# Hidden layer of the mixed quads: row-major products on four column tiles, evacuated by ScalarE and transposed back on TensorE

A Trainium2 kernel in raw Bass, reviewed for correctness before it was run.

## The reference

~~~python
import numpy as np
import jax
import jax.numpy as jnp
def _softmax(x, axis=-1):
    return jax.nn.softmax(x, axis=axis)
def _gelu(x):
    return jax.nn.gelu(x, approximate=True)
def _silu(x):
    return jax.nn.silu(x)
def _sigmoid(x):
    return jax.nn.sigmoid(x)
def _layernorm(x, axis=-1, eps=1e-05):
    m = jnp.mean(x, axis=axis, keepdims=True)
    v = jnp.var(x, axis=axis, keepdims=True)
    return (x - m) / jnp.sqrt(v + eps)
def _scatter_add(tgt, idx, src, axis=0):
    return tgt.at[idx].add(src)
def _segment_sum(src, seg, n):
    return jax.ops.segment_sum(src, seg, n)
kernel_name = 'mk_flamingo_gated_d1_seqx_r4_9af99c'
def setup_inputs(seed: int=0):
    np.random.seed(seed)
    _w = jnp.asarray
    def _rec_inputs():
        import jax
        import jax.numpy as jnp
        _rk = jax.random.key(seed)
        x = -0.0003929 + 0.9999 * jax.random.normal(jax.random.fold_in(_rk, 1), (8, 256, 256), jnp.float32)
        _lenS = 256 - jax.random.randint(jax.random.fold_in(_rk, 7), (8,), 0, max(1, 256 // 4) + 1, jnp.int32)
        _lenS2 = 120 - jax.random.randint(jax.random.fold_in(_rk, 8), (8,), 0, max(1, 120 // 4) + 1, jnp.int32)
        _ctx_1024P = jax.random.normal(jax.random.fold_in(_rk, 11), (8, 16, 256), jnp.float32)
        _ctx_1024c = jax.random.dirichlet(jax.random.fold_in(_rk, 511), 0.3 * jnp.ones((16,), jnp.float32), (8, 120))
        _ctx_1024t = jnp.einsum('bsk,bkd->bsd', _ctx_1024c, _ctx_1024P)
        _ctx_1024t = _ctx_1024t * jax.lax.rsqrt(jnp.mean(jnp.square(_ctx_1024t)) + 1e-12) * 0.953939
        ctx_1024 = 2.81802e-05 + 1.00001 * (_ctx_1024t + 0.3 * jax.random.normal(jax.random.fold_in(_rk, 611), (8, 120, 256), jnp.float32))
        _g = jax.random.normal(jax.random.fold_in(_rk, 9001), (2, 1), jnp.float32)
        _g = jnp.sign(_g) * jnp.maximum(jnp.abs(_g), 1.0) + (_g == 0) * 1.0
        g_xattn = _g[0]
        g_ffn = _g[1]
        return (x, ctx_1024, g_xattn, g_ffn)
    x, ctx_1024, g_xattn, g_ffn = _rec_inputs()
    def _L0_xattn_setup():
        import jax, jax.numpy as jnp
        import numpy as np
        QUERY_DIM = 256
        HIDDEN_DIM = 256
        key = jax.random.key(seed)
        k1, k2, k3, k4 = jax.random.split(key, 4)
        query = jax.random.normal(k1, (8, 512, QUERY_DIM), dtype=jnp.float32)
        info = jax.random.normal(k2, (8, 512, HIDDEN_DIM), dtype=jnp.float32)
        bound = 1.0 / np.sqrt(QUERY_DIM)
        W = jax.random.uniform(k3, (HIDDEN_DIM, QUERY_DIM), jnp.float32, -bound, bound)
        b = jax.random.uniform(k4, (HIDDEN_DIM,), jnp.float32, -bound, bound)
        return {'query': query, 'info': info, 'W': W, 'b': b}
    _L0_xattn_all = _L0_xattn_setup()
    _L0_xattn_in = {k: v for k, v in _L0_xattn_all.items() if k in ('W', 'b')}
    del _L0_xattn_all
    def _L0_ffn_setup():
        import jax, jax.numpy as jnp
        import numpy as np
        N_HEADS = 4
        key = jax.random.key(seed)
        k1, k2, k3, k4 = jax.random.split(key, 4)
        dmodel, n_experts, expert_size = (256, 64, 128)
        B, S = (4, 512)
        x = jax.random.normal(k1, (B, S, dmodel), dtype=jnp.float32)
        expert_sel = jax.random.normal(k2, (n_experts, dmodel), dtype=jnp.float32) * dmodel ** (-0.5)
        keys = jax.random.normal(k3, (n_experts, dmodel, expert_size), dtype=jnp.float32) * dmodel ** (-0.5)
        values = jax.random.normal(k4, (n_experts, expert_size, dmodel), dtype=jnp.float32) * (n_experts * expert_size) ** (-0.5)
        return {'x': x, 'expert_sel': expert_sel, 'keys': keys, 'values': values}
    _L0_ffn_all = _L0_ffn_setup()
    _L0_ffn_in = {k: v for k, v in _L0_ffn_all.items() if k in ('expert_sel', 'keys', 'values')}
    del _L0_ffn_all
    return {'x': x, 'ctx_1024': ctx_1024, 'g_xattn': g_xattn, 'g_ffn': g_ffn, 'L0_xattn_W': _L0_xattn_in['W'], 'L0_xattn_b': _L0_xattn_in['b'], 'L0_ffn_expert_sel': _L0_ffn_in['expert_sel'], 'L0_ffn_keys': _L0_ffn_in['keys'], 'L0_ffn_values': _L0_ffn_in['values']}
def reference(x, ctx_1024, g_xattn, g_ffn, L0_xattn_W, L0_xattn_b, L0_ffn_expert_sel, L0_ffn_keys, L0_ffn_values):
    import jax
    import jax.numpy as jnp
    def _L0_xattn_ref(query, info, W, b):
        import jax, jax.numpy as jnp
        import numpy as np
        QUERY_DIM = 256
        HIDDEN_DIM = 256
        q = jnp.einsum('bsq,hq->bsh', query, W) + b
        scores = jax.nn.softmax(jnp.einsum('bsh,bmh->bsm', q, info), axis=-1)
        return jnp.einsum('bsm,bmh->bsh', scores, info)
    def _L0_ffn_ref(x, expert_sel, keys, values):
        import jax, jax.numpy as jnp
        import numpy as np
        N_HEADS = 4
        B, S, d = x.shape
        n_experts = keys.shape[0]
        xf = x.reshape(-1, d)
        N = xf.shape[0]
        logits = xf @ expert_sel.T
        sel = jax.nn.sigmoid(logits)
        sel_val, sel_idx = jax.lax.top_k(sel, N_HEADS)
        gates = jnp.zeros((N, n_experts), dtype=x.dtype)
        gates = gates.at[jnp.arange(N)[:, None], sel_idx].set(sel_val)
        h = jnp.einsum('nd,kde->nke', xf, keys)
        scores = jax.nn.relu(h) * gates[:, :, None]
        out = jnp.einsum('nke,kev->nv', scores, values)
        return out.reshape(B, S, -1)
    x = x + jnp.tanh(g_xattn[0]) * _L0_xattn_ref(_layernorm(x, axis=-1), ctx_1024, L0_xattn_W, L0_xattn_b)
    x = x + jnp.tanh(g_ffn[0]) * _L0_ffn_ref(_layernorm(x, axis=-1), L0_ffn_expert_sel, L0_ffn_keys, L0_ffn_values)
    return x
_drawn_inputs = setup_inputs
def setup_inputs(seed=0):
    import zlib
    import numpy as np
    out = dict(_drawn_inputs(seed))
    spreads = {}
    factors = {}
    for name, (base, spread) in spreads.items():
        noise = np.random.default_rng([zlib.crc32(name.encode()), seed]).standard_normal(out[name].shape)
        drawn = base * np.exp(spread * noise) if base else spread * noise
        out[name] = jnp.asarray(drawn.astype(out[name].dtype))
    for name, factor in factors.items():
        out[name] = (out[name] * factor).astype(out[name].dtype)
    return out
~~~

## The kernel before

This version passed the check below.

Parts that the change does not touch are left out, as marked.

~~~python
from contextlib import ExitStack
import concourse.bass as bass
from concourse import mybir
from concourse.bass import ds
F32 = mybir.dt.float32
BF16 = mybir.dt.bfloat16
I32 = mybir.dt.int32
U32 = mybir.dt.uint32
ALU = mybir.AluOpType
ACT = mybir.ActivationFunctionType
AX = mybir.AxisListType
P = 128
EPS = 1e-5
TABLES = "natural_log_exp_and_others"
class At:
    def __init__(self, offset, register=None, step=0):
        self.offset, self.register, self.step = offset, register, step
    def __add__(self, n):
        return At(self.offset + n, self.register, self.step)
    def __sub__(self, n):
        return self + -n
    @property
    def value(self):
        return self.offset if self.register is None else self.register * self.step + self.offset
    def div(self, n):
        return At(self.offset // n, self.register, self.step // n)
    def mod(self, n):
        return self.offset % n
def after(engine, semaphore, count, each=1):
    if not isinstance(count, At):
        count = At(count)
    if count.register is None and count.offset <= 0:
        return
    engine.wait_ge(semaphore, count.value * each)
def flamingo_block(nc, x, ctx, g_xattn, g_ffn, w_q, b_q, expert_sel, keys, values, out):
    B, S, D = x.shape
    M = ctx.shape[1]
    E = expert_sel.shape[0]
    F = keys.shape[2]
    K = 4
    N = B * S
    C = D // P
    T = N // P
    TB = S // P
    MS = M + E
    OS = D + E
    W = D + 1
    Q = 4
    H = P // Q
    PITCH = P + N
    NOWHERE = float(1 << 20)
    FR = 2
    FE = 16
    RB = 5
    R = 10
    ALONE = 40
    MIXED = "eeqeeqeeeqeeqeeqe" * 2
    GROUPS = 2
    TILES = ALONE + len(MIXED)
    QUADS = MIXED.count("q")
    GE, GQ = (MIXED.count(kind) // GROUPS for kind in "eq")
    V = 2
    REST = 25
    RING = 3
    PAIRS = R // 2
    UNITS = N * K // H - Q * Q
    SPARE = Q * (QUADS + REST * V)
    PAIR = 2 * M
    PT = 2 * TB
    ADDED = (1, 3, 6, 8, 10, 13)
    LATE = 24
    FREE_KEYS, FREE_VALUES = 56, (50, 61)
    LATE_LOADS = 5
    assert (D, M <= P, F, C, TB, E, N * K) == (2 * P, True, P, 2, 2, 64, 8192)
    assert R == PAIRS * V and TILES % 2 == 0 and REST % PAIRS == 0 and Q * (QUADS + REST * V) >= UNITS
    assert ALONE + MIXED.count("e") == E and E - LATE >= ALONE and ALONE % R == 0 and MIXED[:2] == "ee"
    assert MIXED == MIXED[:len(MIXED) // GROUPS] * GROUPS
    x_batches = x.rearrange("b (p s) d -> p b (s d)", p=P)
    out_tiles = out.rearrange("b (p s) d -> p b s d", p=P)
    x_slots = nc.dram_tensor("x_slots", [E * PITCH, W], F32).ap()
    slot_blocks = x_slots.rearrange("(e b r) w -> e b (r w)", e=E, r=FR)
    y_rows = nc.dram_tensor("y_rows", [N * K, D], F32).ap()
    y_tiles = y_rows.rearrange("(t p k) d -> p t (k d)", p=P, k=K)
    with ExitStack() as stack:
        def sb(name, shape, dt=F32):
            return stack.enter_context(nc.sbuf_tensor(name, shape, dt))
        def sem(name):
            return stack.enter_context(nc.semaphore(name))
        bank = stack.enter_context(nc.psum_tensor("bank", [P, 8, 512], F32))
# ... lines 90 to 98 left out
        padding = late_values[:, LATE * D - FR * W:LATE * D]
        assert C * B * MS + B * M <= (FREE_KEYS - E + LATE) * C * F and B * OS <= (FREE_VALUES[0] - E + LATE) * D
        assert (FREE_VALUES[1] - E + LATE) * D <= LATE * D - FR * W
        shared = sb("shared", [P, 2048])
        wq_sb = shared[:, 0:C * D].rearrange("p (c d) -> p c d", c=C)
        ctxT = shared[:, 512:512 + C * PAIR].rearrange("p (c m) -> p c m", c=C)
        statT = shared[0:2, 1024:1024 + 8 * P].rearrange("p (t n) -> p t n", t=8)
        hidT = shared[:, 0:2 * RING * P].rearrange("p (u n) -> p u n", u=2 * RING)
        routing = sb("routing", [P, Q * C * F])
        keys_now = [shared[:, 2 * RING * P:2 * RING * P + Q * C * F].rearrange("p (a f) -> p a f", a=Q),
                    routing[:].rearrange("p (a f) -> p a f", a=Q)]
        values_now = sb("values_now", [P, 2, Q, D])
# ... lines 111 to 122 left out
        gate_neg = sb("gate_neg", [P, 1])
        ident = sb("ident", [P, P])
        eps_col = sb("eps_col", [P, 1])
        ones_bf = sb("ones_bf", [P, P], BF16)
# ... lines 127 to 135 left out
        stats1 = sb("stats1", [P, T, 6])
        mv1 = sb("mv1", [P, T, 2])
        ln1 = sb("ln1", [P, T])
        rstd1 = sb("rstd1", [P, T])
        xT = sb("xT", [P, 2 * RING, D])
        top_dot = sb("top_dot", [P, T])
        neg_max = sb("neg_max", [P, T])
        probs = sb("probs", [P, 2, M])
        row_sum = sb("row_sum", [P, T])
        inv_sum = sb("inv_sum", [P, T])
        probsT = sb("probsT", [M, 2, P])
        stats2 = sb("stats2", [P, T, 6])
        mv2 = sb("mv2", [P, T, 2])
        ln2 = sb("ln2", [P, T])
        rstd2 = sb("rstd2", [P, T])
        top = sb("top", [P, T, 8])
        top_at = sb("top_at", [P, 2, 8], U32)
        chosen = sb("chosen", [P, 4, K, E], BF16)
        picked = routing[:, 0:2 * K * E].rearrange("p (t k e) -> p t k e", t=2, k=K)
        own_dot, logit, odds, score = (
            routing[:, (K + n) * 2 * E:(K + n + 1) * 2 * E].rearrange("p (t e) -> p t e", t=2) for n in range(4))
        pos_i = sb("pos_i", [P, T * K], I32)
        on_diag = sb("on_diag", [E, E])
        end_at = sb("end_at", [E, 1])
        count_i = sb("count_i", [E, 2], I32)
        units_f = sb("units_f", [E, 1])
        units_bf = sb("units_bf", [E, 1], BF16)
        unit_end = sb("unit_end", [E, 1])
        unit_start = sb("unit_start", [E, 1])
        lead = sb("lead", [E, 1])
        done = sb("done", [E, UNITS])
        unit_of = sb("unit_of", [E, UNITS])
        row_f = sb("row_f", [1, UNITS])
        alone_rows = sb("alone_rows", [1, ALONE], I32)
        mixed_rows = sb("mixed_rows", [1, GROUPS, GE + Q * GQ], I32)
        expert_of = sb("expert_of", [1, SPARE], I32)
        rest_rows = sb("rest_rows", [1, SPARE - Q * QUADS], I32)
        used_i = sb("used_i", [1, 2], I32)
        turns_i = sb("turns_i", [1, 1], I32)
        xg = rows[:, 0:R, :]
        y_sb = rows[:, R:2 * R, 0:D]
        xgT = xT
        yg = keys_sb[:].rearrange("p (t a) f -> p t (a f)", t=T)
        diag = values_sb[:].rearrange("p e d -> p (e d)")[:, 0:(len(ADDED) + 1) * K * P].rearrange(
            "p (t k n) -> p t k n", t=len(ADDED) + 1, k=K)
        pX, pPT, pO, rank_ps = bank[:, 0, 0:D], bank[0:M, 5, 0:P], bank[:, 6, 0:OS], bank[:, 4, 0:E]
        pS, pStat = bank[:, 2, 0:MS], bank[0:2, 3, 0:PT * P]
        ctx_ps = bank[:, 7, 0:C * PAIR]
        pBias, pCS = bank[0:2, 1, 0:PAIR], bank[0:M, 1, 256:256 + 2 * E]
        pSel, pBq = bank[:, 1, 256:256 + C * E], bank[:, 1, 0:C]
        def pT(i): return bank[:, i, :]
        def pH(i): return bank[:, (3, 6, 7)[i], 0:2 * P]
        def pY(i): return bank[:, 4 + i, :]
        def pSum(i): return bank[:, 6 + i, 0:D]
        end_ps, total_ps = bank[0:E, 5, 2 * UNITS:2 * UNITS + 1], bank[0:1, 5, 2 * UNITS + 4:2 * UNITS + 5]
        lead_ps, expert_ps = (bank[0:1, 5, n * UNITS:(n + 1) * UNITS] for n in (0, 1))
        ctx_in = [sem(f"ctx_in{i}") for i in range(B // 2)]
        x_in = [sem(f"x_in{i}") for i in range(B)]
        wq_in, bq_in, sel_in, g_in, weights_in = (sem(f"{n}_in") for n in ("wq", "bq", "sel", "g", "weights"))
        ident_ok, ident_zero, ones_ok, consts_ok, g_exp, g_own, tanh_ok = (
            sem(n) for n in ("ident_ok", "ident_zero", "ones_ok", "consts_ok", "g_exp", "g_own", "tanh_ok"))
        sel_own, sel_ok, sel_T, selT_ok, bq_T, wsum_ok, bq_ok = (
            sem(n) for n in ("sel_own", "sel_ok", "sel_T", "selT_ok", "bq_T", "wsum_ok", "bq_ok"))
        c_T, c_Tc, c_M, c_Mc, c_B, c_Bc, c_S, c_Sc = (
            sem(f"c_{n}") for n in ("T", "Tc", "M", "Mc", "B", "Bc", "S", "Sc"))
        a_stats, a_var, a_ln, a_std, a_rstd, a_st, a_stc = (
            sem(f"a_{n}") for n in ("stats", "var", "ln", "std", "rstd", "st", "stc"))
        a_T, a_Tc, a_S, a_dot, a_max, a_exp, a_PT, a_PTc, a_inv, a_O, a_x2 = (
            sem(f"a_{n}") for n in ("T", "Tc", "S", "dot", "max", "exp", "PT", "PTc", "inv", "O", "x2"))
        b_own, b_u, b_stats, b_var, b_ln, b_rstd, b_odds, b_score, b_top, b_at, b_hot = (
            sem(f"b_{n}") for n in ("own", "u", "stats", "var", "ln", "rstd", "odds", "score", "top", "at", "hot"))
        p_R, p_picked, p_pos, p_row, p_rows = (sem(f"p_{n}") for n in ("R", "picked", "pos", "row", "rows"))
        scattered = [sem(f"scattered{i}") for i in range(RB)]
        padding_ok, padded, late_in = sem("padding_ok"), sem("padded"), sem("late_in")
        r_count, r_own, r_first, r_units, r_end, r_unit, r_block, r_table, gates_ok = (
            sem(n) for n in ("r_count", "r_own", "r_first", "r_units", "r_end", "r_unit", "r_block", "r_table",
                             "gates_ok"))
        xg_in = [sem(f"xg_in{i}") for i in range(PAIRS)]
        e_T, e_Tc, e_H, e_h, e_Y, e_y, e_at, e_keys, e_values = (
            sem(f"e_{n}") for n in ("T", "Tc", "H", "h", "Y", "y", "at", "keys", "values"))
        y_out = [sem(f"y_out{i}") for i in range(PAIRS)]
        yg_in = [sem(f"yg_in{i}") for i in range(4)]
        experts_done, diag_ok, y_sum, y_added, y_mixed, out_done = (
            sem(n) for n in ("experts_done", "diag_ok", "y_sum", "y_added", "y_mixed", "out_done"))
        CONSTS = 11
        TABLE = 4
        block = stack.enter_context(nc.Block())
        def live(t):
            return 0 <= t < T
        own_tiles = [t for t in range(T) if t not in ADDED]
        in_pairs = [(t, u) for t, u in zip(own_tiles[0:-2:2], own_tiles[1:-2:2])]
        mixed_at = {t: 2 * K * (n + 1) for n, pair in enumerate(in_pairs) for t in pair}
        mixed_at |= {T - 2: 2 * K * (len(in_pairs) + 1), T - 1: 2 * K * (len(in_pairs) + 1) + K}
        units = [(0, 1), (1, 2)] + [(b, b + 2) for b in range(2, B, 2)]
        groups = [(0, 2), (2, 4)] + [(t, t + PT) for t in range(PT, T, PT)]
        def unit_of_batch(b):
            return next(n for n, (first, last) in enumerate(units) if first <= b < last)
        def group_of_tile(t):
            return next(n for n, (first, last) in enumerate(groups) if first <= t < last)
        CONTEXT_T = {1: 1, 4: 2, 8: 3}
        CONTEXT_M = {0: 1, 2: 2, 5: 3, 9: 4}
        CONTEXT_BS = {1: 1, 3: 2, 6: 3, 10: 4}
        STAT_T = {1: 1, 3: 2, 6: 3, 10: 4}
        def ahead(t):
            return 0 <= t < 2
        def placed_in(s):
            return [t for t in (s - 3, s - 2) if live(t) and ahead(t) == (t == s - 2)]
        def kind_of(t):
            return "e" if t < ALONE else MIXED[t - ALONE] if t < TILES else "q"
        def expert_at(t):
            return sum(kind_of(s) == "e" for s in range(t))
        def quad_at(t):
            return sum(kind_of(s) == "q" for s in range(t))
        quad_tiles = [t for t in range(TILES) if kind_of(t) == "q"]
        def slots_in(p):
            def landed(pair):
                return sum(16 if kind_of(t) == "e" else 16 * Q for t in (2 * pair, 2 * pair + 1))
            return At(sum(landed(n) for n in range(p.mod(PAIRS), p.offset + 1, PAIRS)), p.register, 2 * 16 * Q)
        def rows_by(p):
            return min(2 * p + 1, p + 2, TILES // 2 - 1) + 1
        def hidden_by(p):
            return min(p + 1, TILES // 2 - 1) + 1
        def begun(by, p):
            return range(by(p - 1) if p else 0, by(p))
        def rest_used(eng):
            eng.wait_ge(r_table, TABLE)
            return nc.values_load_multi_w_load_instructions(
                used_i[0:1, 1:2], engines=[eng.engine], min_val=0, max_val=REST * V,
                skip_runtime_bounds_check_because="it follows from a sum over experts of ceil((count - P) / H)")[1][0]
        def block_experts(eng, quad, quads):
            experts = nc.values_load_multi_w_load_instructions(
                expert_of[0:1, ds((quad.value) * Q, Q * quads)], engines=[eng.engine], min_val=0, max_val=E - 1,
                skip_runtime_bounds_check_because="they are sums over one expert's number at most")[1]
            return [experts[Q * n:Q * n + Q] for n in range(quads)]
        def rest_turns(eng, turn, used):
            with eng.If(used > 0):
                with eng.Fori(0, REST // PAIRS) as i:
                    for n in range(PAIRS):
                        with eng.If(used > i * R + n * V):
                            turn(At(TILES // 2 + n, i, PAIRS), At(QUADS + n * V, i, R))
        @block.sync
        def _(sp):
            def context_in(n):
# ... lines 279 to 318 left out
            def turn_alone(first):
                at_rows = rows_at(alone_rows[0:1, first:first + R], R)
                for u in range(R):
                    if u % 2 == 0:
                        buffer_free(At((first + u) // 2))
                    load_last(first + u, at_rows[u])
            def group_mixed(n):
# ... lines 326 to 328 left out
                for t in range(ALONE + n * each, ALONE + (n + 1) * each):
                    if t % 2 == 0:
                        buffer_free(At(t // 2))
                    if kind_of(t) == "e":
                        load_last(t, at_rows[e])
                        e += 1
                    else:
                        load_blocks(t, at_rows[q:q + Q])
                        q += Q
# ... lines 338 to 354 left out
            used = rest_used(sp)
            def turn(p, quad):
                at_rows = rows_at(rest_rows[0:1, ds(((quad - QUADS).value) * Q, Q * V)], Q * V)
                buffer_free(p)
                for u in range(V):
# ... lines 360 to 375 left out
        def _(pool):
            pool.memset(ident[:], 0.0).then_inc(ident_zero, 1)
            pool.wait_ge(ident_zero, 1)
            pool.affine_select(out=ident[:], in_=ident[:], compare_op=ALU.not_equal, fill=1.0, base=0,
                               pattern=[[-1, P]], channel_multiplier=1).then_inc(ident_ok, 1)
            pool.memset(eps_col[:], EPS).then_inc(consts_ok, 1)
# ... lines 382 to 423 left out
        def _(pe):
# ... lines 425 to 444 left out
            def context_B(n):
# ... lines 446 to 448 left out
                after(pe, c_Sc, n)
                at, width = first % 2 * M, (last - first) * M
                for c in range(C):
                    mm = pe.matmul(pBias[:, 0:width], col_sb[:, c, :], ctxT[:, c, at:at + width],
                                   start=c == 0, stop=c == C - 1)
                mm.then_inc(c_B, 1)
            def context_S(n):
                first, last = units[n]
                pe.wait_ge(c_Tc, first // 2 + 1)
                for b in range(first, last):
                    at = b % 2 * M
                    for c in range(C):
                        mm = pe.matmul(pCS[:, (b - first) * E:(b - first + 1) * E], ctxT[:, c, at:at + M],
                                       m_sb[:, c, 0, M:MS], start=c == 0, stop=c == C - 1)
                mm.then_inc(c_S, 1)
            def x_T(t):
                pe.wait_ge(x_in[t // TB], 16)
                after(pe, a_Tc, t)
                for c in range(C):
                    mm = pe.transpose(pX[:, c * P:(c + 1) * P], xs[:, t, c * P:(c + 1) * P], ident[:])
                mm.then_inc(a_T, 1)
            def stat_T(n):
# ... lines 471 to 473 left out
                for t in range(first, last):
                    mm = pe.transpose(pStat[:, (t - first) * P:(t - first + 1) * P], mv1[:, t, :], ident[:])
                mm.then_inc(a_st, 1)
            def choices(t, mask):
                for k in range(K):
                    mm = pe.matmul(rank_ps, mask[:], chosen[:, t % 4, k, :], start=False, stop=False,
                                   skip_group_check=True)
                return mm
            pe.wait_ge(ident_ok, 1)
            for n in range(8):
                pe.matmul(bank[:, 6, 0:P], ident[:], ident[:], start=True, stop=True)
            context_T(0)
            pe.wait_ge(bq_in, 16)
            pe.transpose(pBq, bq_rows[:], ident[0:C, 0:C]).then_inc(bq_T, 1)
            pe.wait_ge(sel_ok, 1)
            pe.wait_ge(bq_ok, 1)
            for c in range(C):
                mm = pe.transpose(pSel[:, c * E:(c + 1) * E], sel_sb[:, c * P:(c + 1) * P], ident[0:E, 0:E])
            mm.then_inc(sel_T, 1)
            x_T(0)
# ... lines 494 to 501 left out
            def ranks(t):
                pe.wait_ge(b_hot, t + 1)
                after(pe, p_picked, t)
                if t == 0:
                    for n in range(2):
                        pe.matmul(rank_ps, ones_bf[0:1, :], region_bf[:, n, :], start=n == 0, stop=False,
                                  skip_group_check=True)
                else:
                    choices(t - 1, from_)
                choices(t, before).then_inc(p_R, 1)
# ... lines 512 to 533 left out
            for s in range(T + 3):
# ... lines 535 to 538 left out
                if live(t):
                    pe.wait_ge(a_exp, t + 1)
                    after(pe, a_PTc, t)
                    pe.transpose(pPT, probs[:, t % 2, :], ident[:]).then_inc(a_PT, 1)
                    if s == 1:
                        context_B(CONTEXT_BS[s])
# ... lines 545 to 547 left out
                for t in placed_in(s):
                    if not ahead(t):
                        ranks(t)
                if live(s):
                    scores(s)
                t = s - 1
                if live(t) and not ahead(t):
                    attended(t)
                if live(s + 1):
# ... lines 557 to 574 left out
            pe.wait_ge(weights_in, 16 * 2 * (E - LATE) // 8)
            def slots_T(p, ring):
                after(pe, xg_in[p.mod(PAIRS)], slots_in(p))
                for u in range(2):
                    for c in range(C):
                        mm = pe.transpose(pT(ring)[:, u * D + c * P:u * D + (c + 1) * P],
                                          xg[:, 2 * p.mod(PAIRS) + u, c * P:(c + 1) * P], ident[:])
                mm.then_inc(e_T, 1)
            def hidden(u, ring, expert):
                for c in range(C):
                    mm = pe.matmul(pH(ring)[:, u * P:(u + 1) * P], keys_sb[:, expert * C + c, :],
                                   xgT[:, 2 * ring + u, c * P:(c + 1) * P], start=c == 0, stop=c == C - 1)
                return mm
            def hidden_quad(u, ring, quad):
                after(pe, e_keys, quad + 1, Q)
                for a in range(Q):
                    for c in range(C):
                        at = c * P + a * H
                        mm = pe.matmul(pH(ring)[:, u * P + a * H:u * P + (a + 1) * H],
                                       keys_now[quad.mod(2)][:, a, c * F:(c + 1) * F],
                                       xgT[:, 2 * ring + u, at:at + H], start=c == 0, stop=c == C - 1)
                return mm
            def result(u, ring, bank_of, expert):
                return pe.matmul(pY(bank_of)[:, u * D:(u + 1) * D], hidT[:, 2 * ring + u, :], values_sb[:, expert, :],
                                 start=True, stop=True)
            def result_quad(u, ring, bank_of, quad):
                after(pe, e_values, quad + 1, Q)
                for a in range(Q):
                    mm = pe.matmul(pY(bank_of)[a * H:(a + 1) * H, u * D:(u + 1) * D],
                                   hidT[:, 2 * ring + u, a * H:(a + 1) * H], values_now[:, quad.mod(2), a, :],
                                   start=True, stop=True, tile_position=(0, a * H))
                return mm
            pe.wait_ge(c_Mc, len(units))
            for n in range(8):
                pe.matmul(bank[:, 7, 0:D], ident[:], values_sb[:, 0, :], start=True, stop=True)
            pe.wait_ge(r_table, TABLE)
            for p in range(TILES // 2):
                for n in begun(rows_by, p):
                    slots_T(At(n), n % RING)
                for n in begun(hidden_by, p):
                    if n == ALONE // 2:
                        pe.wait_ge(late_in, 16 * LATE_LOADS)
                    pe.wait_ge(e_Tc, n + 1)
                    for u in range(2):
                        t = 2 * n + u
                        mm = (hidden(u, n % RING, expert_at(t)) if kind_of(t) == "e" else
                              hidden_quad(u, n % RING, At(quad_at(t))))
                    mm.then_inc(e_H, 1)
                pe.wait_ge(e_h, p + 1)
                after(pe, e_y, p - 1)
                for u in range(2):
                    t = 2 * p + u
                    mm = (result(u, p % RING, p % 2, expert_at(t)) if kind_of(t) == "e" else
                          result_quad(u, p % RING, p % 2, At(quad_at(t))))
                mm.then_inc(e_Y, 1)
            used = rest_used(pe)
            def turn(p, quad):
                slots_T(p, 0)
                after(pe, e_Tc, p + 1)
                for u in range(V):
                    mm = hidden_quad(u, 0, quad + u)
                mm.then_inc(e_H, 1)
                after(pe, e_h, p + 1)
                for u in range(V):
                    mm = result_quad(u, 0, 0, quad + u)
                mm.then_inc(e_Y, 1)
            rest_turns(pe, turn, used)
            pe.transpose(bank[0:M, 0, 0:P], ident[:, 0:M], ident[:]).then_inc(experts_done, 1)
            for n, t in enumerate(ADDED + (T - 1,)):
                at, end = (0, D) if t in ADDED else (D // 2, D)
                pe.wait_ge(diag_ok, n + 1)
                pe.wait_ge(yg_in[t % 4], 16 * (t // 4 + 1))
                after(pe, y_added, n - 1)
                pe.matmul(pSum(n % 2)[:, at:end], ident[:], xs[:, t, at:end], start=True, stop=False)
                for k in range(K):
                    mm = pe.matmul(pSum(n % 2)[:, at:end], diag[:, n, k, :], yg[:, t, k * D + at:k * D + end],
                                   start=False, stop=k == K - 1)
                mm.then_inc(y_sum, 1)
        @block.scalar
        def _(act):
# ... lines 655 to 659 left out
            def context_T(n):
                act.wait_ge(c_T, n + 1)
                after(act, c_B, n + 1 if n else 0)
                after(act, c_S, n + 1 if n else 0)
                act.copy(ctxT.rearrange("p c m -> p (c m)"), ctx_ps).then_inc(c_Tc, 1)
            def context_M(n):
                first, last = units[n]
                act.wait_ge(c_M, n + 1)
                act.copy(m_sb[:, :, first:last, 0:M],
                         ctx_ps.rearrange("p (c b m) -> p c b m", c=C, b=2)[:, :, first % 2:first % 2 + last - first, :]
                         ).then_inc(c_Mc, 1)
            def context_B(n):
                first, last = units[n]
                act.wait_ge(c_B, n + 1)
                after(act, c_S, n + 1 if n else 0)
                act.copy(bias_sb[:, first * M:last * M], pBias[:, 0:(last - first) * M]).then_inc(c_Bc, 1)
            def context_S(n):
                first, last = units[n]
                act.wait_ge(c_S, n + 1)
                act.copy(ctx_sb[:, first:last, D:OS],
                         pCS.rearrange("p (b e) -> p b e", b=2)[:, 0:last - first, :]).then_inc(c_Sc, 1)
            def deviation(n):
# ... lines 682 to 686 left out
            def stat_T(n):
                first, last = groups[n]
                act.wait_ge(a_st, n + 1)
                after(act, a_S, last - 2 * PT)
                at = first % (2 * PT)
                act.copy(statT[:, at:at + last - first, :].rearrange("p t n -> p (t n)"),
                         pStat[:, 0:(last - first) * P]).then_inc(a_stc, 1)
            def x_T(t):
                act.wait_ge(a_T, t + 1)
                after(act, a_S, t - 1)
                act.copy(xT[:, t % 2, :], pX).then_inc(a_Tc, 1)
            context_T(0)
            act.wait_ge(bq_T, 1)
            act.copy(col_sb[:, :, 1:2], pBq.rearrange("p (c a) -> p c a", a=1)).then_inc(bq_ok, 1)
            act.wait_ge(sel_T, 1)
            act.copy(m_sb[:, :, 0:2, M:MS],
                     pSel.rearrange("p (c a e) -> p c a e", c=C, a=1).broadcast_to([P, C, 2, E])).then_inc(selT_ok, 1)
            x_T(0)
# ... lines 705 to 720 left out
            def row_copies(t):
                n = t % RB * K
                act.wait_ge(p_row, t + 1)
                act.copy(rows[:, n:n + K, D:W],
                         result_row[:, t * K:(t + 1) * K].rearrange("p (k a) -> p k a", a=1)).then_inc(p_rows, 1)
                act.copy(rows[:, n + 1:n + K, 0:D],
                         rows[:, n:n + 1, 0:D].broadcast_to([P, K - 1, D])).then_inc(p_rows, 1)
            def deviation_behind(t):
# ... lines 729 to 732 left out
            for s in range(T + 3):
                t = s - 2
                if live(t):
                    if ahead(t):
                        row_copies(t)
                    else:
                        chances(t)
                if s - 1 in CONTEXT_BS:
# ... lines 741 to 754 left out
                t = s - 2
                if live(t) and not ahead(t):
                    row_copies(t)
                t = s
                if live(t):
# ... lines 760 to 763 left out
                    after(act, b_u, t - 1)
                    act.copy(own_dot[:, t % 2, :], pS[:, M:MS]).then_inc(b_own, 1)
                if live(s + 1):
                    x_T(s + 1)
                if s - 1 in CONTEXT_M:
                    context_M(CONTEXT_M[s - 1])
                if s - 1 in CONTEXT_T:
                    context_T(CONTEXT_T[s - 1])
                if s == 0:
                    deviation(1)
                if s in STAT_T and STAT_T[s] > 1:
                    deviation(STAT_T[s])
                t = s - 1
                if live(t) and not ahead(t):
                    deviation_behind(t)
            def rows_out(p, ring):
                after(act, e_T, p + 1)
                act.copy(xgT[:, 2 * ring:2 * ring + 2, :].rearrange("p u d -> p (u d)"), pT(ring)).then_inc(e_Tc, 1)
            def results_out(p, bank_of):
                after(act, e_Y, p + 1)
                after(act, y_out[p.mod(PAIRS)], p.div(PAIRS), 2 * 16)
                n = 2 * p.mod(PAIRS)
                act.copy(y_sb[:, n:n + 2, :], pY(bank_of).rearrange("p (u d) -> p u d", u=2)).then_inc(e_y, 1)
            for p in range(TILES // 2):
                for n in begun(rows_by, p):
                    rows_out(At(n), n % RING)
                results_out(At(p), p % 2)
            used = rest_used(act)
            def turn(p, quad):
                rows_out(p, 0)
                results_out(p, 0)
            rest_turns(act, turn, used)
            for b in range(B):
                for t in range(TB * b, TB * (b + 1)):
                    if t in ADDED:
                        act.wait_ge(y_sum, ADDED.index(t) + 1)
                        act.copy(xs[:, t, :], pSum(ADDED.index(t) % 2)).then_inc(y_added, 1)
                    if t == T - 1:
                        act.wait_ge(y_sum, len(ADDED) + 1)
                        act.copy(xs[:, t, D // 2:D], pSum(len(ADDED) % 2)[:, D // 2:D]).then_inc(y_added, 1)
                for part in ([slice(0, TB)] if b < B - 1 else [slice(0, 1), slice(1, TB)]):
                    tiles = range(TB * b + part.start, TB * b + part.stop)
                    for t in tiles:
                        if t in ADDED:
                            act.wait_ge(y_added, ADDED.index(t) + 1)
                        else:
                            act.wait_ge(y_mixed, mixed_at[t])
                        if t == T - 1:
# ... lines 812 to 814 left out
        def _(dve):
# ... lines 816 to 848 left out
            def picks(t):
                dve.wait_ge(p_R, t + 1)
                dve.tensor_tensor(picked[:, t % 2, :, :], chosen[:, t % 4, :, :],
                                  rank_ps.rearrange("p (a e) -> p a e", a=1).broadcast_to([P, K, E]),
                                  ALU.mult).then_inc(p_picked, 1)
# ... lines 854 to 887 left out
            def choose(t):
                dve.wait_ge(b_at, t + 1)
                after(dve, p_R, t - 2)
                dve.tensor_tensor(chosen[:, t % 4, :, :],
                                  iota_f[:, 0:E].rearrange("p (a e) -> p a e", a=1).broadcast_to([P, K, E]),
                                  top_at[:, t % 2, 0:K].rearrange("p (k a) -> p k a", a=1).broadcast_to([P, K, E]),
# ... lines 894 to 900 left out
            for s in range(T + 3):
# ... lines 902 to 911 left out
                t = s - 2
                if live(t) and not ahead(t):
                    row(t)
                for n in placed_in(s):
                    if not ahead(n):
                        picks(n)
                if live(t) and not ahead(t):
                    best(t)
                for n in placed_in(s):
                    if not ahead(n):
                        places(n)
                if live(s):
                    highest(s)
                if live(t) and not ahead(t):
                    best_at(t)
                    choose(t)
                if live(s - 1) and not ahead(s - 1):
                    behind_attention(s - 1)
                t = s - 1
# ... lines 931 to 979 left out
            own(dve.reciprocal(gate, top[:, :, 0:K]),
                dve.tensor_scalar(gate_neg[:], gate_tanh[:, 1:2], -1.0, None, ALU.mult))
            def relu(p, ring):
                after(dve, e_H, p + 1)
                dve.tensor_scalar(hidT[:, 2 * ring:2 * ring + 2, :].rearrange("p u n -> p (u n)"), pH(ring), 0.0, None,
                                  ALU.max).then_inc(e_h, 1)
            def keep_places(p):
                after(dve, xg_in[p.mod(PAIRS)], slots_in(p))
                n = 2 * p.mod(PAIRS)
                dve.tensor_copy(result_at[:, ds(p.value * 2, 2)].rearrange("p (u a) -> p u a", a=1),
                                xg[:, n:n + 2, D:W]).then_inc(e_at, 1)
            def keys_out(quad, experts):
                for a, expert in enumerate(experts):
                    dve.tensor_copy(keys_now[quad.mod(2)][:, a, :],
                                    keys_sb[:, ds(expert * C, C), :].rearrange("p c f -> p (c f)")).then_inc(e_keys, 1)
            def values_out(quad, experts):
                for a, expert in enumerate(experts):
                    dve.tensor_copy(values_now[:, quad.mod(2), a, :],
                                    values_sb[:, ds(expert, 1), :].rearrange("p a n -> p (a n)")).then_inc(e_values, 1)
            experts = []
            for p in range(TILES // 2):
# ... lines 1001 to 1011 left out
                for quad, t in enumerate(quad_tiles):
                    if t // 2 == p + 4:
                        keys_out(At(quad), experts[quad])
                    if t // 2 == p + 2:
                        if quad >= 2:
                            dve.wait_ge(e_Y, quad_tiles[quad - 2] // 2 + 1)
                        values_out(At(quad), experts[quad])
            used = rest_used(dve)
            def turn(p, quad):
                experts = block_experts(dve, quad, V)
                keep_places(p)
# ... lines 1023 to 1036 left out
            def combine(parts):
                n = mixed[0]
                for k in range(K):
                    for u, (t, at) in enumerate(parts):
                        after(dve, y_mixed, n + len(parts) * (k - 1) + u + 1)
                        dve.scalar_tensor_tensor(
                            out=xs[:, t, at], in0=yg[:, t, k * D + at.start:k * D + at.stop],
                            scalar=gate[:, t, k:k + 1], in1=xs[:, t, at], op0=ALU.mult, op1=ALU.add).then_inc(y_mixed, 1)
                mixed[0] = n + len(parts) * K
            mixed = [0]
# ... lines 1047 to 1054 left out
_INS = ["x", "ctx_1024", "g_xattn", "g_ffn", "L0_xattn_W", "L0_xattn_b", "L0_ffn_expert_sel",
        "L0_ffn_keys", "L0_ffn_values"]
def kernel(**inputs):
# ... lines 1058 to 1062 left out
    for name in _INS:
        a = np.ascontiguousarray(inputs[name])
        arrays[f"in_{name}"] = a
        args.append(nc.dram_tensor(f"in_{name}", a.shape, mybir.dt.from_np(a.dtype), kind="ExternalInput").ap())
    out = nc.dram_tensor("out", arrays["in_x"].shape, F32, kind="ExternalOutput").ap()
# ... lines 1068 to 1070 left out
~~~

## The change

In the unrolled expert phase, a quad tile holds four 32-row blocks that can belong to four experts. The old code streamed only 32 columns per matmul against a full 128-column weight load. The new code makes the 32 rows the stationary operand and streams the 128 key columns, so the four blocks sit on four column tiles and fill one [128, F] PSUM area. ScalarE copies that area to SBUF space left over from routing, and one TensorE transpose, issued behind the previous pair's result, puts it where the relu expects it. The dynamic rest turns keep the old path.

~~~diff
--- before.py
+++ after.py
@@ -150,8 +150,9 @@
         rstd2 = sb("rstd2", [P, T])
         top = sb("top", [P, T, 8])
         top_at = sb("top_at", [P, 2, 8], U32)
         chosen = sb("chosen", [P, 4, K, E], BF16)
+        quad_out = chosen[:].rearrange("p t k e -> p (t k e)").bitcast(F32).rearrange("p (n f) -> p n f", f=F)
         picked = routing[:, 0:2 * K * E].rearrange("p (t k e) -> p t k e", t=2, k=K)
         own_dot, logit, odds, score = (
             routing[:, (K + n) * 2 * E:(K + n + 1) * 2 * E].rearrange("p (t e) -> p t e", t=2) for n in range(4))
         pos_i = sb("pos_i", [P, T * K], I32)
@@ -185,8 +186,9 @@
         pSel, pBq = bank[:, 1, 256:256 + C * E], bank[:, 1, 0:C]
         def pT(i): return bank[:, i, :]
         def pH(i): return bank[:, (3, 6, 7)[i], 0:2 * P]
         def pY(i): return bank[:, 4 + i, :]
+        def pQ(i): return bank[:, (6, 7, 3)[i], 2 * P:2 * P + F]
         def pSum(i): return bank[:, 6 + i, 0:D]
         end_ps, total_ps = bank[0:E, 5, 2 * UNITS:2 * UNITS + 1], bank[0:1, 5, 2 * UNITS + 4:2 * UNITS + 5]
         lead_ps, expert_ps = (bank[0:1, 5, n * UNITS:(n + 1) * UNITS] for n in (0, 1))
         ctx_in = [sem(f"ctx_in{i}") for i in range(B // 2)]
@@ -209,8 +211,9 @@
         padding_ok, padded, late_in = sem("padding_ok"), sem("padded"), sem("late_in")
         r_count, r_own, r_first, r_units, r_end, r_unit, r_block, r_table, gates_ok = (
             sem(n) for n in ("r_count", "r_own", "r_first", "r_units", "r_end", "r_unit", "r_block", "r_table",
                              "gates_ok"))
+        e_Q, e_Qc = sem("e_Q"), sem("e_Qc")
         xg_in = [sem(f"xg_in{i}") for i in range(PAIRS)]
         e_T, e_Tc, e_H, e_h, e_Y, e_y, e_at, e_keys, e_values = (
             sem(f"e_{n}") for n in ("T", "Tc", "H", "h", "Y", "y", "at", "keys", "values"))
         y_out = [sem(f"y_out{i}") for i in range(PAIRS)]
@@ -246,8 +249,9 @@
             return sum(kind_of(s) == "e" for s in range(t))
         def quad_at(t):
             return sum(kind_of(s) == "q" for s in range(t))
         quad_tiles = [t for t in range(TILES) if kind_of(t) == "q"]
+        assert all(t // 2 < u // 2 for t, u in zip(quad_tiles, quad_tiles[1:]))
         def slots_in(p):
             def landed(pair):
                 return sum(16 if kind_of(t) == "e" else 16 * Q for t in (2 * pair, 2 * pair + 1))
             return At(sum(landed(n) for n in range(p.mod(PAIRS), p.offset + 1, PAIRS)), p.register, 2 * 16 * Q)
@@ -256,8 +260,10 @@
         def hidden_by(p):
             return min(p + 1, TILES // 2 - 1) + 1
         def begun(by, p):
             return range(by(p - 1) if p else 0, by(p))
+        def quads_of(p):
+            return [(u, 2 * p + u) for u in range(2) if kind_of(2 * p + u) == "q"]
         def rest_used(eng):
             eng.wait_ge(r_table, TABLE)
             return nc.values_load_multi_w_load_instructions(
                 used_i[0:1, 1:2], engines=[eng.engine], min_val=0, max_val=REST * V,
@@ -593,8 +599,20 @@
                         mm = pe.matmul(pH(ring)[:, u * P + a * H:u * P + (a + 1) * H],
                                        keys_now[quad.mod(2)][:, a, c * F:(c + 1) * F],
                                        xgT[:, 2 * ring + u, at:at + H], start=c == 0, stop=c == C - 1)
                 return mm
+            def quad_rows(u, ring, quad):
+                after(pe, e_keys, quad + 1, Q)
+                for c in range(C):
+                    for a in range(Q):
+                        at = c * P + a * H
+                        mm = pe.matmul(pQ(ring)[a * H:(a + 1) * H, :], xgT[:, 2 * ring + u, at:at + H],
+                                       keys_now[quad.mod(2)][:, a, c * F:(c + 1) * F], start=c == 0, stop=c == C - 1,
+                                       tile_position=(0, a * H))
+                mm.then_inc(e_Q, 1)
+            def quad_turned(u, ring, quad):
+                after(pe, e_Qc, quad + 1)
+                return pe.transpose(pH(ring)[:, u * P:(u + 1) * P], quad_out[:, quad.mod(2), :], ident[:])
             def result(u, ring, bank_of, expert):
                 return pe.matmul(pY(bank_of)[:, u * D:(u + 1) * D], hidT[:, 2 * ring + u, :], values_sb[:, expert, :],
                                  start=True, stop=True)
             def result_quad(u, ring, bank_of, quad):
@@ -614,20 +632,26 @@
                 for n in begun(hidden_by, p):
                     if n == ALONE // 2:
                         pe.wait_ge(late_in, 16 * LATE_LOADS)
                     pe.wait_ge(e_Tc, n + 1)
+                    for u, t in quads_of(n):
+                        quad_rows(u, n % RING, At(quad_at(t)))
                     for u in range(2):
                         t = 2 * n + u
-                        mm = (hidden(u, n % RING, expert_at(t)) if kind_of(t) == "e" else
-                              hidden_quad(u, n % RING, At(quad_at(t))))
-                    mm.then_inc(e_H, 1)
+                        if kind_of(t) == "e":
+                            mm = hidden(u, n % RING, expert_at(t))
+                    if not quads_of(n):
+                        mm.then_inc(e_H, 1)
                 pe.wait_ge(e_h, p + 1)
                 after(pe, e_y, p - 1)
                 for u in range(2):
                     t = 2 * p + u
                     mm = (result(u, p % RING, p % 2, expert_at(t)) if kind_of(t) == "e" else
                           result_quad(u, p % RING, p % 2, At(quad_at(t))))
                 mm.then_inc(e_Y, 1)
+                for n in begun(hidden_by, p):
+                    for u, t in quads_of(n):
+                        quad_turned(u, n % RING, At(quad_at(t))).then_inc(e_H, 1)
             used = rest_used(pe)
             def turn(p, quad):
                 slots_T(p, 0)
                 after(pe, e_Tc, p + 1)
@@ -778,16 +802,22 @@
                     deviation_behind(t)
             def rows_out(p, ring):
                 after(act, e_T, p + 1)
                 act.copy(xgT[:, 2 * ring:2 * ring + 2, :].rearrange("p u d -> p (u d)"), pT(ring)).then_inc(e_Tc, 1)
+            def quad_rows_out(quad, ring):
+                after(act, e_Q, quad + 1)
+                act.copy(quad_out[:, quad.mod(2), :], pQ(ring)).then_inc(e_Qc, 1)
             def results_out(p, bank_of):
                 after(act, e_Y, p + 1)
                 after(act, y_out[p.mod(PAIRS)], p.div(PAIRS), 2 * 16)
                 n = 2 * p.mod(PAIRS)
                 act.copy(y_sb[:, n:n + 2, :], pY(bank_of).rearrange("p (u d) -> p u d", u=2)).then_inc(e_y, 1)
             for p in range(TILES // 2):
                 for n in begun(rows_by, p):
                     rows_out(At(n), n % RING)
+                for n in begun(hidden_by, p):
+                    for u, t in quads_of(n):
+                        quad_rows_out(At(quad_at(t)), n % RING)
                 results_out(At(p), p % 2)
             used = rest_used(act)
             def turn(p, quad):
                 rows_out(p, 0)
~~~

## The check

The check is the build for the chip, then a run in the instruction-level simulator with its race detector on. The run must end, and the outputs must be finite and agree with the reference within bounds. The ways it can end:

A. it passes
B. a data race: two accesses to the same memory (SBUF, PSUM or DRAM) that nothing orders, a PSUM bank conflict among them
C. a semaphore race: a wait that different increments can meet, or an increment or clear that is not ordered with a wait and can change what the wait sees
D. deadlock or hang: instructions wait on each other for ever, whether the build finds the cycle, the simulator stops, or the run times out
E. NaN or inf turns up in an output or on the way
F. wrong values: finite, but they differ from the reference by more than the check allows
G. a read of memory that was never written or still holds another tile's data, or an access out of bounds
H. the build refuses the kernel: no space, an operand or instruction that the hardware rules do not allow, or a check of the builder such as low-precision accumulation
I. the chip stops the program with an error

## The review, before the run

**Schedule.** Quad tiles are 42, 45, 49, 52, 55, 59, 62, 66, 69, 72. Their pairs are 21, 22, 24, 26, 27, 29, 31, 33, 34, 36, so the new assert holds and each such pair has one quad and one "e" tile. In steady state, PE trip p runs `slots_T(p+2)`, the hidden work of pair p+1, `result(p)`, then `quad_turned` for pair p+1.

**PSUM banks.** For pair n, `pQ(n%3)` lies in the bank of `pH((n+1)%3)`, columns 256 to 383.
- The last reader of that bank is the relu of pair n-2. PE passed `pe.wait_ge(e_h, p + 1)` for it in trip n-2, and `quad_rows` runs in trip n-1.
- Between `e_Q` and `e_Qc`, PE writes only `pH(n%3)` and `pY`. DVE can be reading only `pH((n-1)%3)`. ScalarE therefore has the `pQ` bank alone.
- The next write to that bank is the hidden work of pair n+1 in trip n, after `after(pe, e_Qc, quad + 1)`.
- Adjacent quad pairs (21/22, 26/27, 33/34) are safe too, because the earlier `pQ` is drained one trip before its bank becomes the next pair's `pH`.

**Accumulation.** `for c` outside `for a` leaves four groups open in one bank. Each covers exactly 32 partitions. The Trainium skill's PSUM page says a start clears bits per bank and 32-partition quadrant, and that groups in different quadrants are independent. `start=c == 0` for one block thus leaves the others' bits alone. The residual risk is a stricter group check. The column-tile form already appears in `result_quad`.

**`quad_out` over `chosen`.** 4·4·64 bf16 values are 512 fp32 words, or four slots of 128, and two are used.
- The shown readers of `chosen` are `choices` on PE and `picks` on DVE. Both belong to routing, before PE passes `r_table`. ScalarE's first write follows `e_Q`, late in PE order and behind `e_keys` from DVE.
- Slot reuse: `quad_rows(q)` follows `quad_turned(q-1)` in PE order, so `e_Q` also covers the read by q-2.
- The copy writes all 128×128 words before the transpose reads them. The size-changing `bitcast` is on a flat contiguous view.

**Semaphores.** `e_Q` and `e_Qc` rise once per quad, ten each. `e_H` still rises once per pair, in pair order: from the last `hidden` matmul, or from `quad_turned`. PE order makes the latter cover the "e" half. Pair 36 is handled in trip 35, so rest turns start from the same `e_H` count as before.

**Operand reuse.** `quad_rows` reads `keys_now` before the later `e_H`, so any `keys_out` protected by `e_H` stays protected. `xgT` is overwritten only after `e_T` of pair n+3, issued in PE trip n+1.

**Deadlock.** `quad_turned` in trip p needs ScalarE to pass `rows_out(p+2)` and `quad_rows_out`; both depend on earlier PE work in that trip. `results_out(p)` comes afterwards. `e_H` of a quad pair now follows `result(p)`, which needs the relu of pair p, and that needs only the previous trip's `e_H`. Keys arrive from DVE three trips ahead.

This is the place that deserves the least trust: the start of DVE's pair loop is left out. A DVE wait there for `e_H` of pair p+1 before the relu of pair p would now close a cycle. The unguarded `keys_out`, four pairs ahead with quads as little as three pairs apart from their second predecessor, suggests instead that DVE runs the relu of pair p+1 in trip p. That order is safe.

**Values.** `pQ[row, f]` sums the same products in the same c order, and the transpose gives `pH[f, a*H + r]` as before. Unused rows already passed through a TensorE transpose in `slots_T`.

Chances: A 78%, B 4%, C 1%, D 5%, E 1%, F 3%, G 1%, H 6%, I 1%.

Forecast: A

## The result

The version passed the check. It also gave the right result on a Trainium2 chip.

## An earlier try

An earlier version of this change failed with a data race:

~~~text
PsumBankConflict: PSUM bank conflict (core 0): Activation READ(bank) and the earlier PE WRITE(bank) both use PSUM bank 3, partitions 0-31, and nothing orders them: the earlier instruction is PE instruction #569 and engine Activation is only synchronized with PE instructions through #567. Two engines may not access one 2048-byte PSUM bank within the same 32-partition quadrant at the same time, reads included and whether or not their bytes overlap (here partitions 0-127 on PE and 0-127 on Activation): the bank is one single-ported RAM per partition and the hardware does not arbitrate. On trn2 the NEFF runs to completion and NRT reports TRAINIUM_NC_ERROR_TYPE_PSUM_COLLISION (NRT_EXEC_COMPLETED_WITH_ERR, code 1004), a colliding read can return corrupted data and a colliding Activation or DVE write is mostly dropped; measured for every pairing of a PE write, an Activation read or write and a DVE read or write in one block, clean across quadrants and across banks. Order the two with a semaphore wait, or put them on different banks. (neuron-cc's scheduler fences such pairs, in a pass concourse does not run; Tile serializes the accesses to each PSUM bank.)
[cut]
~~~

From that version to this one:

~~~diff
--- before.py
+++ after.py
@@ -181,19 +181,19 @@
             "p (t k n) -> p t k n", t=len(ADDED) + 1, k=K)
         pX, pPT, pO, rank_ps = bank[:, 0, 0:D], bank[0:M, 5, 0:P], bank[:, 6, 0:OS], bank[:, 4, 0:E]
         pS, pStat = bank[:, 2, 0:MS], bank[0:2, 3, 0:PT * P]
         ctx_ps = bank[:, 7, 0:C * PAIR]
         pBias, pCS = bank[0:2, 1, 0:PAIR], bank[0:M, 1, 256:256 + 2 * E]
         pSel, pBq = bank[:, 1, 256:256 + C * E], bank[:, 1, 0:C]
         def pT(i): return bank[:, i, :]
         def pH(i): return bank[:, (3, 6, 7)[i], 0:2 * P]
         def pY(i): return bank[:, 4 + i, :]
-        def pQ(i): return bank[:, (3, 6, 7)[i], 2 * P:2 * P + F]
+        def pQ(i): return bank[:, (6, 7, 3)[i], 2 * P:2 * P + F]
         def pSum(i): return bank[:, 6 + i, 0:D]
         end_ps, total_ps = bank[0:E, 5, 2 * UNITS:2 * UNITS + 1], bank[0:1, 5, 2 * UNITS + 4:2 * UNITS + 5]
         lead_ps, expert_ps = (bank[0:1, 5, n * UNITS:(n + 1) * UNITS] for n in (0, 1))
         ctx_in = [sem(f"ctx_in{i}") for i in range(B // 2)]
         x_in = [sem(f"x_in{i}") for i in range(B)]
         wq_in, bq_in, sel_in, g_in, weights_in = (sem(f"{n}_in") for n in ("wq", "bq", "sel", "g", "weights"))
         ident_ok, ident_zero, ones_ok, consts_ok, g_exp, g_own, tanh_ok = (
             sem(n) for n in ("ident_ok", "ident_zero", "ones_ok", "consts_ok", "g_exp", "g_own", "tanh_ok"))
         sel_own, sel_ok, sel_T, selT_ok, bq_T, wsum_ok, bq_ok = (
~~~

## Which parts matter

Each of these was run through the same check:

- the change without its part at lines 618 to 630 (from `for u in range(2):`) of the kernel before: deadlocked ("DeadlockException: Deadlock detected! / simulate(): machine quiescent with 23 timeline(s) still parked — deadlock: /   core 0 I-1592: parked on SemWait { wait: SyncWait { sync_type: semaphore, id: 202, ant_name: Some("e_y"), wait_mode: sem_ge_imm, wait_value: Some(21), wait_reg: None }, receive_overhead_ns: 8 }")

## Why

**The bank of `pQ`.** This is the riskiest place, and the earlier try decides it. Quad tile 42 is in pair 21. For a quad pair n, PE trip n-1 runs `quad_rows`, whose last matmul raises `e_Q`. The "e" half's `hidden` then follows and writes `pH(n%3)`. ScalarE starts `act.copy(quad_out[:, quad.mod(2), :], pQ(ring))` on `e_Q` alone, so nothing orders that copy against the `hidden` write.

With `(3, 6, 7)[i]` in `pQ`, both accesses used one bank, at disjoint columns. The tool named bank 3, which is ring 0, and a PE write to partitions 0-127. A matmul of `quad_rows` writes only 32 partitions, and `quad_turned` first waits for `e_Qc`, so the write fits `hidden`. The only difference from that try to the passing version is `(6, 7, 3)[i]`.

The new order puts `pQ` of pair n in the bank of `pH((n+1)%3)`, the only one of the three banks that is free at that moment:
- Its last reader was the relu of pair n-2. PE waited for that in trip n-2 at `pe.wait_ge(e_h, p + 1)`.
- Its next writer is the hidden work of pair n+1 in trip n. That stands after `quad_turned` in trip n-1, which waits `after(pe, e_Qc, quad + 1)`.
- Between raising `e_Q` and passing the wait for `e_Qc`, PE writes only `pH(n%3)` and `pY`.

The third rotation, `(7, 3, 6)`, would share a bank with `pH((n-1)%3)`. The relu of pair n-1 may still be reading there, since PE waits for it only after `quad_rows`. That variant was not run.

**PE and ScalarE must change together.** With the hunk of PE's pair loop left out, PE keeps `hidden_quad` and never raises `e_Q`. ScalarE in trip 20 runs `rows_out` for pair 22, then `quad_rows_out` for pair 21, then `results_out(20)`. It stops at the second, so `e_y` stays at 20 and the printed wait for 21 is never met.

PE's own wait for 21 is in trip 22. It stands behind `pe.wait_ge(e_Tc, n + 1)` for pair 23, which needs 24. ScalarE has given only 23, for pairs 0 to 22, so PE parks there at the latest. The printed waiter must then belong to lines left out.

**`e_H`.** `if not quads_of(n):` and `quad_turned(...).then_inc(e_H, 1)` give one increment per pair, in pair order. For a quad pair the increment stands after the "e" half in PE order, so it covers both halves. Dropping the `if` would raise `e_H` before the transpose (not run).

**One quad per pair.** `pQ` takes only the ring. Two quads in one pair would write the same area and raise `e_H` twice. The new assert `t // 2 < u // 2` excludes it; the pairs are 21, 22, 24, 26, 27, 29, 31, 33, 34, 36.

**Open groups.** `for c` outside `for a` keeps four accumulations open in one bank. Each covers one 32-partition quadrant through its output slice `pQ(ring)[a * H:(a + 1) * H, :]`. The Trainium skill's PSUM page says that a start clears bits only in the quadrants it writes, and that groups in different quadrants are independent. Blocks that shared a quadrant would not be independent in this way (not run).

**`quad_out`.** It reuses `chosen` after routing, in two slots of 128 fp32 words. A slot's next `quad_rows` follows the earlier `quad_turned` in PE order, so `e_Q` also orders the copy after the old read.

**Not settled.** The start of DVE's pair loop is not printed. The pass shows that its relu order closes no cycle with the later `e_H`, but not which order it is. Whether the change is faster is not shown.

## On a chip

A simulator pass alone leaves open whether four accumulation groups open on four quadrants of one bank, and the overlap of ScalarE's read with PE's writes to other banks, behave the same on silicon. The Trainium skill's PSUM page reports the second as measured clean on trn2 and says of the first that groups in different quadrants of one bank are independent, and the result states that this version gave the right output on a Trainium2 chip. No speed is shown.

## The review in hindsight

The forecast was right, and the step that decided it was the bank count: "Between `e_Q` and `e_Qc`, PE writes only `pH(n%3)` and `pY`. DVE can be reading only `pH((n-1)%3)`. ScalarE therefore has the `pQ` bank alone." The earlier try failed exactly where that sentence would not hold, with `pQ` in the bank of `pH(n%3)`. The review also placed the last reader and the next writer of the bank by trip, which covers both ends of its reuse.

Its doubt about the left-out DVE loop was reasonable. It argued from the unguarded `keys_out` that the relu runs one pair ahead, and the run found no deadlock. The stricter group check that it allowed for did not appear. No real flaw shows.

## What to carry to other kernels

When a result is parked in spare columns of a PSUM bank, list every write and read that any engine may make to that bank from the first write of the result to the wait for its copy. Disjoint columns do not help: the bank and the 32-partition quadrant are the unit. In a rotating set of banks, work out which one is drained and not yet refilled at that moment, because moving the scratch by one position separated a bank conflict from a pass here. When a step gains a handoff to another engine, check that producer and consumer change together, since a consumer whose signal is never raised also stops everything behind it in its queue.
